# A change to a kernel

A Trainium2 kernel in raw Bass for eight cores. Each change is traced through the code before it is run; then its result is given, and at the end why.

## The inputs

From the reference program:

~~~python
kernel_name = 'mk_lm_tower_d2_tok_ids2048_r4_9e42ef'
~~~

The reference program's inputs, by name, type and shape, before any split over the cores:

~~~text
x: int32 [4, 512]
L0_tok_ts_w: float32 [129]
L0_tok_pos_w: float32 [1023]
L0_attn_wq_a: float32 [384, 512]
L0_attn_q_norm_w: float32 [384]
L0_attn_wq_b: float32 [3072, 384]
L0_attn_wkv_a: float32 [192, 512]
L0_attn_kv_norm_w: float32 [128]
L0_attn_wkv_b: float32 [4096, 128]
L0_attn_wo: float32 [512, 2048]
L0_ffn_w_gate_up: float32 [2816, 512]
L0_ffn_w_down: float32 [512, 1408]
L1_attn_wq: float32 [512, 512]
L1_attn_wk: float32 [512, 256]
L1_attn_wv: float32 [512, 256]
L1_attn_wo: float32 [512, 512]
L1_ffn_c_fc: float32 [512, 2048]
L1_ffn_c_proj: float32 [512, 2048]
~~~

## The kernel

This version passes the check below. Parts that the changes do not touch are left out, as marked.

~~~python
from contextlib import ExitStack
import numpy as np
import concourse.bass as bass
from concourse import mybir
F32 = mybir.dt.float32
F32R = mybir.dt.float32r
BF16 = mybir.dt.bfloat16
I32 = mybir.dt.int32
ALU = mybir.AluOpType
ACT = mybir.ActivationFunctionType
AX = mybir.AxisListType.X
P = 128
NCORES = 8
S = 512
D = 512
TT = S // P
NT = TT
KT = D // P
QT = TT // 2
NH = 16
LORA = 128
QLORA = 384
QK = QLORA // P
ROPE = 64
QKV0 = QLORA + LORA + ROPE
SCALE0 = float(LORA + ROPE) ** -0.5
INTER = 1408
# ... lines 28 to 30 left out
PAIRS, HALVES, HALF = NH // 2, NH, S // 2
# ... lines 32 to 37 left out
MAGIC = 12582912.0
W0_AHEAD = 4
C_ID, C_MASK, C_ROPEK, C_RQ1, C_RK1, C_OWN, C_N = 0, 128, 256, 768, 1024, 1280, 1282
C_ROPEQ, C_ALL = C_N, C_N + 2 * S
def constants(half):
    c = np.zeros((P, C_ALL), np.float32)
    r = np.arange(P)
    c[:, C_ID:C_ID + P] = np.eye(P)
    c[:, C_MASK:C_MASK + P] = np.where(r[None, :] <= r[:, None], 0.0, -1e30)
    pos = np.arange(S, dtype=np.float32)
    inv = (1.0 / 10000.0 ** (np.arange(0, ROPE, 2, dtype=np.float32) / ROPE)).astype(np.float32)
# ... lines 49 to 55 stand in the diff
    ang = (pos[:, None] * inv[None, :]).astype(np.float32)
    cos, sin = np.cos(ang), np.sin(ang)
    t = np.concatenate([np.repeat(cos, 2, 1), np.stack([-sin, sin], -1).reshape(S, HD)], 1)
    t = t.reshape(TT, P, 2 * HD)
    c[:, C_RK1:C_RK1 + TT * 2 * HD] = t.transpose(1, 0, 2).reshape(P, -1)
    t = t[QT * half:QT * (half + 1)] * SCALE1
    c[:, C_RQ1:C_RQ1 + QT * 2 * HD] = t.transpose(1, 0, 2).reshape(P, -1)
    c[:, C_OWN + half] = 1.0
    return c
S_TS, S_QN, S_KV, S_GRP, S_ID32, S_EXT, S_N = 0, 8, 11, 12, 13, 45, 61
def small_rows(ts_w, q_norm_w, kv_norm_w, following):
    c = np.zeros((P, S_N), np.float32)
    r = np.arange(P)
    c[:, S_TS:S_TS + PASSES] = np.repeat(ts_w[:BUCKETS].reshape(PASSES, BPP).T, P // BPP, axis=0)
    c[:, S_QN:S_QN + QK] = q_norm_w.reshape(QK, P).T
    c[:, S_KV] = kv_norm_w
    c[:, S_GRP] = r // 32
    c[:, S_ID32:S_ID32 + 32] = (r[:, None] % 32 == np.arange(32)[None, :])
    c[:, S_EXT:S_EXT + NT * 4] = np.concatenate([following.reshape(NT * 4, 32).T] * 4, 0).view(np.float32)
    return c
def tower_kernel(nc, a, out):
    ctx = ExitStack()
    with ctx:
        def sb(name, shape, dt=F32, c=ctx, side="left"):
            return c.enter_context(nc.sbuf_tensor(name, shape, dt, side=side))
        def sem(name, c=ctx):
            return c.enter_context(nc.semaphore(name))
# ... lines 83 to 88 left out
        PS = ctx.enter_context(nc.psum_tensor("PS", [P, 8, 512], F32))
        H = sb("H", [P, NT, D])
        CST = sb("CST", [P, C_N])
        IDB = sb("IDB", [P, P], BF16)
        MASKB = sb("MASKB", [P, P], BF16)
        STAT = sb("STAT", [P, TT, 6])
        MV = sb("MV", [P, TT, 2])
        NHALF = sb("NHALF", [P, 2 * TT])
# ... lines 97 to 100 left out
        ident = CST[:, C_ID:C_ID + P]
# ... lines 102 to 112 left out
        def barrier(eng, clears=False):
# ... lines 114 to 134 left out
        WQN = sb("WQN", [P, W0_AHEAD, QLORA], F32, arena_l, "right")
# ... lines 136 to 141 left out
        OPS = sb("OPS", [P, NOP, S], F32R, arena_h)
# ... lines 143 to 148 left out
        TRIG = sb("TRIG", [P, 2, S], F32, arena_h)
        PARTS = 2
        SPAN = 4 * S // PARTS
        with ExitStack() as ar:
            XB = sb("XB", [P, S], I32, ar)
            EXTF = sb("EXTF", [P, NT * 4], F32, ar)
            BITS = sb("BITS", [P, 2, 4 * S], I32, ar)
            EXB = sb("EXB", [P, 2, 4 * S], BF16, ar)
            MSK = sb("MSK", [P, PASSES, 4 * S], BF16, ar)
            POSW = sb("POSW", [P, S + D - P], F32, ar)
# ... lines 159 to 164 left out
            SQ = sb("SQ", [P, 2, QLORA + LORA], F32, ar)
# ... lines 166 to 168 left out
            KR = sb("KR", [P, 2, 2, ROPE], F32, ar)
            QL = sb("QL", [P, 2, QLORA], F32, ar)
            CN = sb("CN", [P, 2, LORA], F32, ar)
            KP = sb("KP", [P, 2, 2 * ROPE], F32, ar)
# ... lines 173 to 193 left out
        RAW_Q, RAW_C = PS[:, RAW_BANK, 0:QLORA], PS[:, RAW_BANK, QLORA:QLORA + LORA]
        RAW_K, KP_TURNED = PS[:, ROPE_BANK, 0:ROPE], PS[:, ROPE_BANK, P:2 * P]
        C_TURNED = PS[:, TURN_BANK0, QLORA:QLORA + LORA]
        def part(t, u, x):
# ... lines 198 to 213 left out
        def rope_weights(eng, p):
            eng.dma_start(WR[:, p % 2, :, :], a["wpe"][p].rearrange("(k p) c -> p k c", p=P)).then_inc(wr_loaded[p % 2], 16)
        def split_weights(eng, h):
# ... lines 217 to 222 left out
            eng.tensor_tensor(WL[:, u, :, :], WQ[:, u, :, :], WH[:, u, :, :].bitcast(F32), ALU.subtract)\
               .then_inc(wl_ready, 1)
        def split_rope_weights(eng, p):
# ... lines 226 to 231 left out
            eng.tensor_tensor(WRL[:, u, :, :], WR[:, u, :, :], WRH[:, u, :, :].bitcast(F32), ALU.subtract)\
               .then_inc(rl_ready, 1)
        def e_sync(eng):
# ... lines 235 to 237 left out
            eng.dma_start(POSW[:, :], bass.AP(a["pos_w"].tensor, 0, [[1, P], [1, S + D - P]])).then_inc(s_pos, 16)
# ... lines 239 to 241 left out
            for h in range(NH):
# ... lines 243 to 248 left out
                if h == 8:
# ... lines 250 to 252 left out
                    eng.dma_start(TRIG[:, :, :], a["consts"][:, C_ROPEQ:].rearrange("p (r n) -> p r n", r=2))\
                       .then_inc(trig_loaded, 16)
            eng.wait_ge(trig_loaded, 16)
        def e_pool(eng):
            eng.memset(NHALF[:, :], -0.5).then_inc(s_pre, 1)
            eng.memset(ONES[:, :], 1.0).then_inc(s_pre, 1)
            def value_low(n):
                eng.wait_ge(hi_ready, HIS * (n + 1))
                f = OPS[:, :, n * P:(n + 1) * P]
                eng.tensor_tensor(f[:, VLO, :], CN[:, n % 2, :], f[:, VH, :].bitcast(F32), ALU.subtract).then_inc(vlo_ready, 1)
# ... lines 263 to 265 left out
            def rms(n):
                eng.wait_ge(ssq_ready, 2 * n + 2)
                eng.tensor_scalar(MSQ[:, n, :], SSQ[:, n, :], 1e-6, 1.0, ALU.add, ALU.mult).then_inc(msq_ready, 1)
# ... lines 269 to 286 left out
        def e_act(eng):
            def exponent(n):
                if n >= 2:
                    eng.wait_ge(mask_ready, (n - 1) * PASSES)
                for x in range(PARTS):
                    eng.wait_ge(expo_ready, PARTS * n + x + 1)
                    eng.activation(part(EXB, n % 2, x), part(BITS, n % 2, x), ACT.Relu, bias=-127.0).then_inc(exb_ready, 1)
            def weights(*heads):
                for h in heads:
# ... lines 296 to 299 left out
                    eng.activation(flat(WQKE[:, u, :, :]), PS[:, QK_BANK, 0:QLORA], ACT.Copy).then_inc(wqk_sb, 1)
                    eng.wait_ge(wvo_ps, h + 1)
                    eng.activation(head_out_weights(h), PS[:, VO_BANK, :], ACT.Copy, scale=KVW).then_inc(wvo_sb, 1)
            def xnt(n):
# ... lines 304 to 306 left out
                eng.activation(flat(XNT[:, n % 2, :, :]), PS[:, XT_BANK0, :], ACT.Copy).then_inc(xt_ready, 1)
            def squares(n):
                eng.wait_ge(raw_ps, n + 1)
                eng.activation(SQ[:, n % 2, QLORA:], RAW_C, ACT.Square, scale=LORA ** -0.5,
                               accum_out=SSQ[:, n, 0:1]).then_inc(ssq_ready, 1)
                eng.activation(SQ[:, n % 2, 0:QLORA], RAW_Q, ACT.Square, scale=QLORA ** -0.5,
                               accum_out=SSQ[:, n, 1:2]).then_inc(ssq_ready, 1)
            def latents(n):
# ... lines 315 to 318 left out
                eng.activation(CN[:, n % 2, :], RAW_C, ACT.Copy, scale=RMS[:, n, 0:1]).then_inc(latent_ready, 1)
                eng.activation(QL[:, n % 2, :], RAW_Q, ACT.Copy, scale=RMS[:, n, 1:2]).then_inc(latent_ready, 1)
            def high(n):
                f = OPS[:, :, n * P:(n + 1) * P]
                eng.wait_ge(kt_ps, n + 1)
                eng.activation(f[:, KH, :], KP_TURNED, ACT.Copy).then_inc(hi_ready, 1)
                for k in range(QK):
                    eng.activation(f[:, QH + k, :], PS[:, TURN_BANK0, k * P:(k + 1) * P], ACT.Copy, scale=QNS[:, k:k + 1])\
                       .then_inc(hi_ready, 1)
                eng.activation(f[:, CH_, :], C_TURNED, ACT.Copy, scale=KVW).then_inc(hi_ready, 1)
                eng.activation(f[:, VH, :], CN[:, n % 2, :], ACT.Copy).then_inc(hi_ready, 1)
            eng.dma_start(XB[:, :], a["x"].to_broadcast([P, S])).then_inc(s_ids, 16)
# ... lines 331 to 365 left out
        def e_dve(eng):
            def table_parts():
                k = 0
                for part in range(3):
                    src = TSC if part == 0 else TSR[:, part - 1, :]
                    eng.tensor_copy(TSH[:, part, :], src).then_inc(s_tab, 1)
                    eng.wait_ge(s_tab, k + 1)
                    eng.tensor_copy(TSF[:, part, :], TSH[:, part, :]).then_inc(s_tab, 1)
                    eng.wait_ge(s_tab, k + 2)
                    k += 2
                    if part < 2:
                        eng.tensor_tensor(TSR[:, part, :], src, TSF[:, part, :], ALU.subtract).then_inc(s_tab, 1)
                        k += 1
                        eng.wait_ge(s_tab, k)
                for part in range(3):
                    eng.tensor_tensor(TAB[:, part, :, :], ID32.unsqueeze(1).to_broadcast([P, PASSES, 32]),
                                      TSF[:, part, :].unsqueeze(2).to_broadcast([P, PASSES, 32]), ALU.mult).then_inc(s_tab, 1)
            def expo(n):
                if n >= 2:
                    eng.wait_ge(exb_ready, PARTS * (n - 1))
                for r in range(4):
                    eng.tensor_scalar(BITS[:, n % 2, r * S:(r + 1) * S].bitcast(F32), XB[:, :], EXTF[:, 4 * n + r:4 * n + r + 1],
                                      None, ALU.subtract).then_inc(diff_ready, 1)
                for x in range(PARTS):
                    eng.wait_ge(diff_ready, 4 * n + 4 // PARTS * (x + 1))
                    b = part(BITS, n % 2, x)
                    eng.tensor_scalar(b, b, 1, 24, ALU.logical_shift_left, ALU.logical_shift_right).then_inc(expo_ready, 1)
            def masks(n, q0, q1):
                for q in range(q0, q1):
# ... lines 395 to 398 left out
                    eng.tensor_scalar(MSK[:, q, :], EXB[:, n % 2, :], GRP, float(BPP * q),
                                      ALU.subtract, ALU.is_equal).then_inc(mask_ready, 1)
            def add_pos(n):
# ... lines 402 to 404 left out
                eng.tensor_tensor(H[:, n, :], PS[:, n % 2, :], POSW[:, n * P:n * P + D], ALU.add).then_inc(h_ready, 1)
            def moments(n):
# ... lines 407 to 411 left out
                eng.tensor_scalar(LNS[:, LSQ, n:n + 1], MV[:, n, 1:2], 1e-5, None, ALU.add).then_inc(ln_var_ready, 1)
            def norm(n):
# ... lines 414 to 416 left out
                eng.tensor_scalar(XN[:, n % 2, :], H[:, n, :], MV[:, n, 0:1], LNS[:, LRSTD, n:n + 1], ALU.subtract, ALU.mult)\
                   .then_inc(xn_ready, 1)
            def rope_key(n):
# ... lines 420 to 425 left out
                ropek = CST[:, C_ROPEK + n * 2 * ROPE:C_ROPEK + (n + 1) * 2 * ROPE]
                eng.tensor_tensor(KR[:, u, 0, :], RAW_K, ropek[:, 0:ROPE], ALU.mult).then_inc(kr_done, 1)
                eng.tensor_tensor(KR[:, u, 1, 0:32], RAW_K[:, 32:64], ropek[:, ROPE:ROPE + 32], ALU.mult).then_inc(kr_done, 1)
                eng.tensor_tensor(KR[:, u, 1, 32:64], RAW_K[:, 0:32], ropek[:, ROPE + 32:2 * ROPE], ALU.mult).then_inc(kr_done, 1)
                eng.wait_ge(kr_done, n * 3 + 3)
                for r in range(2):
                    eng.tensor_tensor(KP[:, u, r * ROPE:(r + 1) * ROPE], KR[:, u, 0, :], KR[:, u, 1, :],
                                      ALU.add).then_inc(kp_ready, 1)
            def low(n):
                f = OPS[:, :, n * P:(n + 1) * P]
                eng.wait_ge(hi_ready, HIS * n + 1)
                eng.tensor_tensor(f[:, KLO, :], KP_TURNED, f[:, KH, :].bitcast(F32), ALU.subtract).then_inc(lo_ready, 1)
                eng.wait_ge(hi_ready, HIS * n + QK + 2)
                for k in range(QK):
                    eng.scalar_tensor_tensor(f[:, QLO + k, :], PS[:, TURN_BANK0, k * P:(k + 1) * P], QNS[:, k:k + 1],
                                             f[:, QH + k, :].bitcast(F32), ALU.mult, ALU.subtract).then_inc(lo_ready, 1)
                eng.scalar_tensor_tensor(f[:, CLO, :], C_TURNED, KVW, f[:, CH_, :].bitcast(F32),
                                         ALU.mult, ALU.subtract).then_inc(lo_ready, 1)
# ... lines 444 to 462 left out
            eng.tensor_copy(IDB[:, :], ident).then_inc(s_pre, 1)
# ... lines 464 to 489 left out
        def e_pe(eng):
# ... lines 491 to 503 left out
            def buckets(n, q0, q1):
                for q in range(q0, q1):
# ... lines 506 to 508 left out
                    for part in range(3):
                        for r in range(4):
                            mm = eng.matmul(PS[32 * r:32 * r + 32, n % 2, :], TAB[:, part, q, :],
                                            MSK[:, q, r * S:(r + 1) * S],
                                            start=(q == 0 and part == 0), stop=(q == PASSES - 1 and part == 2))
                    mm.then_inc(mask_used, 1)
            def xt(n):
# ... lines 516 to 520 left out
                for k in range(KT):
                    mm = eng.transpose(PS[:, XT_BANK0, k * P:(k + 1) * P], XN[:, n % 2, k * P:(k + 1) * P], ident)
                mm.then_inc(xt_ps, 1)
            def raw(n, *tiles):
                for k in tiles:
# ... lines 526 to 532 left out
                    eng.matmul(PS[:, RAW_BANK, :], XNT[:, n % 2, k, :], WA[:, k, 0:QLORA + LORA], start=(k == 0), stop=(k == KT - 1))
                    mm = eng.matmul(RAW_K, XNT[:, n % 2, k, :], WA[:, k, QLORA + LORA:], start=(k == 0), stop=(k == KT - 1))
                if k == KT - 1:
                    mm.then_inc(raw_ps, 1)
            def turn(n):
# ... lines 538 to 541 left out
                eng.transpose(KP_TURNED, KP[:, u, :], ident)
                eng.wait_ge(latent_ready, 2 * n + 2)
                eng.transpose(C_TURNED, CN[:, u, :], ident)
                for k in range(QK):
                    mm = eng.transpose(PS[:, TURN_BANK0, k * P:(k + 1) * P], QL[:, u, k * P:(k + 1) * P], ident)
# ... lines 547 to 590 left out
        CUT, RING = INTER // 2, 3
# ... lines 592 to 596 left out
        FW = sb("FW", [P, RING, CUT], F32, arena_q, "right")
# ... lines 598 to 600 left out
        fw_in = [sem("fw_in%d" % i) for i in range(RING)]
# ... lines 602 to 611 left out
        def ring_load(eng, i):
            if i >= RING:
                eng.wait_ge(fw_used, i - RING + 1)
            if i < T1:
                src = a["w_gate_up"].rearrange("(p t) k -> t p k", p=P)[i]
            elif i < NATURAL:
                t, c = divmod(i - T1, 2)
                src = a["w_down"].rearrange("(p t) k -> t p k", p=P)[t][:, c * CUT:(c + 1) * CUT]
            elif i < NATURAL + KT * 4:
                k, c = divmod(i - NATURAL, 4)
                src = a["w1T"][k * P:(k + 1) * P, c * CUT:(c + 1) * CUT]
            else:
                k = i - NATURAL - KT * 4
                src = a["w2T"][k * P:(k + 1) * P, :]
            eng.dma_start(FW[:, i % RING, 0:ring_cols(i)], src).then_inc(fw_in[i % RING], 16)
# ... lines 627 to 641 left out
            else:
                k = i - SUMS // 2
                src = a["c_projT"][k * P:(k + 1) * P, :]
            eng.dma_start(WVO[:, i % SRING, :], src).then_inc(gs_in[i % SRING], 16)
        def sum_act(eng, i):
            w = WVO[:, i % SRING, :]
            eng.wait_ge(gs_in[i % SRING], 16 * (i // SRING + 1))
            eng.activation(w, w, ACT.Abs, accum_out=GABS[:, i:i + 1]).then_inc(gs_used, 1)
        def head_pieces(h):
            if 1 <= h <= SCALE_AT:
                return range(PEAKS * (h - 1), PEAKS * h)
# ... lines 653 to 659 stand in the diff
                   for r in range(2) for c0, c1 in ((0, ROWS1), (ROWS1, ROWS1 + ROWS2))]
            if h == SCALE_AT + 1:
                eng.wait_ge(fw_scale, 2)
                for r in range(2):
                    eng.dma_start(scr[2 * r], FSC[:, r, 0:T1]).then_inc(fw_scr, 16)
                    eng.dma_start(scr[2 * r + 1], FSC[:, r, T1:]).then_inc(fw_scr, 16)
            if h == SCALE_AT + 2:
                eng.wait_ge(fw_scr, 64)
                eng.dma_start(SW[:, :], scale_scr[1:2].to_broadcast([P, ROWS1 + ROWS2])).then_inc(fw_rows, 16)
            if h == NH:
                eng.wait_ge(fw_mul, TURNED)
                eng.dma_start(SW[:, :], scale_scr[0:1].to_broadcast([P, ROWS1 + ROWS2])).then_inc(fw_rows, 16)
        def weight_peak(eng, i):
            eng.wait_ge(fw_in[i % RING], 16 * (i // RING + 1))
            ins = eng.tensor_reduce(FAM[:, i:i + 1], FW[:, i % RING, 0:ring_cols(i)], AX, ALU.max, apply_absolute_value=True)
# ... lines 675 to 690 left out
        def weight_mul(eng, i):
            w = FW[:, i % RING, 0:ring_cols(i)]
            eng.wait_ge(fw_in[i % RING], 16 * (i // RING + 1))
# ... lines 694 to 696 left out
        def weight_round(eng, i):
            eng.wait_ge(fw_mul, i - NATURAL + 1)
            eng.tensor_scalar(piece_rows(i)[1], FW[:, i % RING, 0:ring_cols(i)], MAGIC, MAGIC, ALU.add, ALU.subtract)\
               .then_inc(fw_used, 1)
        def head_muls(h):
            if h < MULS_AT:
                return range(0)
            return range(NATURAL + MULS * (h - MULS_AT), NATURAL + MULS * (h + 1 - MULS_AT))
        def weight_dve(eng, h, j):
            if h < SCALE_AT:
                weight_peak(eng, PEAKS * h + j)
            elif h == SCALE_AT and j == 0:
                weight_scales(eng)
            elif h > MULS_AT and j < MULS:
                weight_round(eng, head_muls(h - 1)[j])
        with ExitStack() as ar:
# ... lines 713 to 724 stand in the diff
            OTL = sb("OTL", [P, 2, S], F32R, ar)
            VOH = sb("VOH", [P, 2, D], F32R, ar)
            VOL = sb("VOL", [P, 2, D], F32R, ar)
        arena_q.close()
        arena_h.close()
        arena_w.close()
        WB = sb("WB", [P, KT, 2 * D])
        WO1 = sb("WO1", [P, KT, D])
        PIECE, PIECES = FF // 2, 4 * KT
        GRING = 3
# ... lines 735 to 753 left out
        def mean_dve(eng):
            eng.wait_ge(mean_ps, 1)
            sums = PS[:, 4, 0:SUMS].rearrange("p (w i) -> p w i", w=2)
            eng.tensor_reduce(WSUM[:, :], sums, AX, ALU.add).then_inc(mean_ready, 1)
# ... lines 758 to 761 left out
        def piece_round(eng, i):
# ... lines 763 to 766 left out
            eng.tensor_scalar(w, w, WSC[:, scale:scale + 1], MAGIC, ALU.mult, ALU.add).then_inc(piece_rounded, 1)
        def piece_cut(eng, i):
            w = GW[:, i % GRING, :]
            eng.wait_ge(piece_rounded, i + 1)
            eng.tensor_scalar(w, w, MAGIC - 1.0, MAGIC + 1.0, ALU.max, ALU.min).then_inc(piece_clipped, 1)
        def piece_out(eng, i):
            if i < PIECES // 2:
                q = CFQ[:, i // 2, (i % 2) * PIECE:(i % 2 + 1) * PIECE]
            else:
                k = 2 * (i - PIECES // 2)
# ... lines 777 to 802 stand in the diff
            return h + 1 + (part or 0)
        def weights_low(eng, h):
            u, (ready, count) = h % 2, vo_at(h)
# ... lines 806 to 811 stand in the diff
                        eng.wait_ge(wqk_out[u], 16 * (NH // 2))
                if h >= 2:
                    eng.wait_ge(wl_ready, h - 1)
                    head_weights(eng, h % 2, h)
                if h % 2 == 0 and h // 2 + 2 < PAIRS:
# ... lines 817 to 828 stand in the diff
                if h < VO_POOL:
                    weights_low(eng, h)
                for i in head_muls(h):
                    weight_mul(eng, i)
                if h + 2 < NH:
                    split_weights(eng, h + 2)
                if h % 2 == 0 and h // 2 + 2 < PAIRS:
                    split_rope_weights(eng, h // 2 + 2)
            for n in range(2):
                rstd_pool(eng, n, MV, f_moments_ready, f_var_ready, f_rstd_ready)
                fx_norm_pool(eng, n)
        def a_dve(eng):
            def query_low(h, u):
                eng.wait_ge(qn_hi, h + 1)
# ... lines 843 to 863 stand in the diff
                eng.tensor_reduce(NMX[:, u, i:i + 1], PS[:, bank, col:col + (i + 1) * P], AX, ALU.max, negate=True)\
                   .then_inc(max_ready, 1)
            def tile_recip(h, u, i):
                eng.wait_ge(p_ready, h * TT + i + 1)
                eng.reciprocal(RSUM[:, u, i:i + 1], SUM[:, u, i:i + 1]).then_inc(rs_ready, 1)
            def turned_low(h, u, i):
                eng.wait_ge(pt_hi, h * 3 + i)
                if i == 1:
                    eng.tensor_tensor(PTL[:, 0, 0:P], PS[:, PTB, 0:P], PTH[:, 0, 0:P].bitcast(F32), ALU.subtract)
                col = P if i == 1 else 0
                eng.tensor_tensor(PTL[:, 0:i + 1, i * P:(i + 1) * P],
                                  PS[:, PTB, col:col + (i + 1) * P].rearrange("p (k q) -> p k q", q=P),
                                  PTH[:, 0:i + 1, i * P:(i + 1) * P].bitcast(F32), ALU.subtract).then_inc(pt_ready, 1)
            def head_out(h, u, part=None):
                q = out_part(part)
                eng.wait_ge(ot_hi, out_count(h, part))
                eng.tensor_tensor(OTL[:, u, q], PS[:, QB, q], OTH[:, u, q].bitcast(F32), ALU.subtract).then_inc(ot_ready, 1)
            rope(0)
            rope_low(0)
            query_low(0, 0)
            rope(1)
            rope_low(1)
            tile_max(0, 0, 0)
            tile_max(0, 0, 1)
            for h in range(NH):
# ... lines 889 to 902 left out
                if h == 0:
                    rope_low(2)
                turned_low(h, u, 1)
                if more:
                    query_low(h + 1, 1 - u)
                if h >= VO_POOL:
                    weights_low(eng, h)
                weight_dve(eng, h, 3)
                turned_low(h, u, 2)
                for j in range(halves_by(h), halves_by(h + 1)):
                    rope(j)
                weight_dve(eng, h, 4)
# ... lines 915 to 925 stand in the diff
            for i in head_muls(NH - 1):
                weight_round(eng, i)
            fx_dve(eng, 0)
        def a_act(eng):
            def query_high(h, u):
                eng.wait_ge(qn_ps, h + 1)
# ... lines 932 to 939 stand in the diff
                    eng.activation(PTH[:, 0, 0:P], PS[:, PTB, 0:P], ACT.Copy)
                col = P if i == 1 else 0
                eng.activation(PTH[:, 0:i + 1, i * P:(i + 1) * P],
                               PS[:, PTB, col:col + (i + 1) * P].rearrange("p (k q) -> p k q", q=P), ACT.Copy).then_inc(pt_hi, 1)
            def tile_exp(h, u, i):
                bank, col = tile_at(u, i)
# ... lines 946 to 952 stand in the diff
            def out_high(h, u, part=None):
                q = out_part(part)
                eng.wait_ge(ot_ps, out_count(h, part))
                eng.activation(OTH[:, u, q], PS[:, QB, q], ACT.Copy).then_inc(ot_hi, 1)
            rope_high(0)
            query_high(0, 0)
            rope_high(1)
            for h in range(NH):
                u, more = h % 2, h + 1 < NH
                tile_exp(h, u, 0)
# ... lines 963 to 966 left out
                tile_exp(h, u, TT - 1)
# ... lines 968 to 980 left out
                for j in range(halves_by(h), halves_by(h + 1)):
# ... lines 982 to 985 left out
        def a_pe(eng):
# ... lines 987 to 993 left out
                    mm = split_product(PS[:, QB, :], (WH[:, u, k, :], WL[:, u, k, :]),
                                       (OPS[:, QH + k, :], OPS[:, QLO + k, :]), k == 0, k == QK - 1)
                mm.then_inc(qn_ps, 1)
            def query_rope(j):
                p, i = divmod(j, 2)
                q = slice(i * HALF, (i + 1) * HALF)
                eng.wait_ge(rl_ready, p + 1)
                for k in range(QK):
                    mm = split_product(rope_psum(j), (WRH[:, p % 2, k, :], WRL[:, p % 2, k, :]),
                                       (OPS[:, QH + k, q], OPS[:, QLO + k, q]), k == 0, k == QK - 1)
# ... lines 1004 to 1010 stand in the diff
                        eng.wait_ge(p_ready, h * TT - 1)
                elif i == 2:
                    if h:
                        eng.wait_ge(p_ready, h * TT)
                else:
                    eng.wait_ge(p_ready, h * TT + 2)
                for r in ((0, 1) if i == 1 else (i,)):
                    w = (r + 1) * P
                    t = slice(r * P, w)
                    bank, col = tile_at(u, r)
                    o = PS[:, bank, col:col + w]
                    split_product(o, (QNH[:, u, t], QNL[:, u, t]), (OPS[:, CH_, 0:w], OPS[:, CLO, 0:w]), True, False)
                    stack = QPS[:, 2 * (p % 2) + e, t]
                    eng.matmul(o, stack, OPS[:, KH, 0:w], start=False, stop=False)
                    eng.matmul(o, stack, OPS[:, KLO, 0:w], start=False, stop=False)
                    mm = eng.matmul(o[:, t], IDB[:, :], MASKB[:, :], start=False, stop=True)
                mm.then_inc(s_ps, 1)
            def turn(h, u, i):
                eng.wait_ge(pn_ready, h * TT + i + 1)
# ... lines 1030 to 1039 stand in the diff
                eng.wait_ge(pt_ready, h * 3 + (1 if part == 0 else 3))
                eng.wait_ge(qp_prod, ROTATIONS * halves_by(h + 1))
                tiles = range(tokens.stop // P)
                for k in tiles:
                    q = slice(max(tokens.start, k * P), tokens.stop)
                    mm = split_product(PS[:, QB, q], (OPS[:, VH, k * P:(k + 1) * P], OPS[:, VLO, k * P:(k + 1) * P]),
                                       (PTH[:, k, q], PTL[:, k, q]), k == 0, k == tiles[-1])
                mm.then_inc(ot_ps, 1)
            def project(h, u, tiles, part=None):
                eng.wait_ge(ot_ready, out_count(h, part))
                eng.wait_ge(*vo_at(h))
                for t in tiles:
                    q = slice(t * P, (t + 1) * P)
# ... lines 1053 to 1061 left out
            for h in range(NH):
# ... lines 1063 to 1075 left out
                for j in range(halves_by(h), halves_by(h + 1)):
                    eng.wait_ge(qn_ready, h + 2)
# ... lines 1078 to 1091 left out
        KT1 = sb("KT1", [P, KVH, S], F32R)
        VB = sb("VB", [P, TT, KVH, HD + 1], F32)
        BXT = sb("BXT", [P, TT, KT, P], F32)
# ... lines 1095 to 1131 left out
        def rstd_pool(eng, n, moments, s_moments, s_v, s_rstd, rows=(LSQ, LRSTD, LNM)):
            sq, rs, nm = (LNS[:, r, n:n + 1] for r in rows)
            eng.wait_ge(s_moments, 2 * n + 2)
            eng.tensor_scalar(sq, moments[:, n, 1:2], 1e-5, 1.0, ALU.add, ALU.mult).then_inc(s_v, 1)
# ... lines 1136 to 1142 left out
        def attention_residual(eng, t):
            eng.wait_ge(w_done, t + 1)
            eng.tensor_tensor(H[:, t, :], PS[:, t, :], H[:, t, :], ALU.add).then_inc(res_done, 1)
            eng.wait_ge(res_done, t + 1)
            moments_dve(eng, t, H, STAT, MV, f_moments_ready)
        def fx_norm_pool(eng, n):
            eng.wait_ge(f_rstd_ready, n + 1)
            eng.tensor_scalar(FXN[:, n, :], H[:, n, :], LNS[:, LNM, n:n + 1], LNS[:, LRSTD, n:n + 1], ALU.add, ALU.mult)\
               .then_inc(f_normed, 1)
        def fx_round_pool(eng, n):
            eng.wait_ge(f_step_ready, 2 * n + 2)
            eng.tensor_scalar(FXN[:, n, :], FXN[:, n, :], LNS[:, LRX, n:n + 1], MAGIC, ALU.mult, ALU.add).then_inc(f_rounded, 1)
        def fx_act(eng, n):
            eng.wait_ge(f_turned_ps, n + 1)
            eng.activation(flat(FXT[:, n, :, :]), PS[:, 0, :], ACT.Copy, bias=-MAGIC).then_inc(f_turned, 1)
# ... lines 1158 to 1164 left out
        def fx_pe(eng, n):
# ... lines 1166 to 1168 left out
            for k in range(KT):
                mm = eng.transpose(PS[:, 0, k * P:(k + 1) * P], FXN[:, n, k * P:(k + 1) * P], ident)
# ... lines 1171 to 1188 left out
        def key_low_dve(eng, n):
            eng.wait_ge(k_high, n + 1)
            k = STKK[:, :, :, :].rearrange("p h (x y) d -> p h x y d", y=2)
            for x in range(2):
                eng.tensor_tensor(k[:, :, x, 1, :], KS[:, :].rearrange("p (h d) -> p h d", d=HD),
                                  k[:, :, x, 0, :].bitcast(F32), ALU.subtract).then_inc(k_low, 1)
        def own_tokens_dve(eng):
            own, other = CST[:, C_OWN:C_OWN + 1], CST[:, C_OWN + 1:C_OWN + 2]
            eng.wait_ge(k_turned, NT)
            eng.tensor_scalar(QXT[:, :, :, :], BXT[:, QT:, :, :], other, None, ALU.mult).then_inc(q_own_ready, 1)
            eng.wait_ge(q_own_ready, 1)
            eng.scalar_tensor_tensor(QXT[:, :, :, :], BXT[:, 0:QT, :, :], own, QXT[:, :, :, :], ALU.mult, ALU.add)\
               .then_inc(q_own_ready, 1)
        def key_sum_pool(eng, n):
# ... lines 1203 to 1205 left out
            eng.tensor_tensor(KS[:, :], KA[:, :], KB[:, :], ALU.add).then_inc(k_rotated, 1)
        def key_norm_pool(eng, n):
# ... lines 1208 to 1210 left out
            eng.tensor_scalar(BXN[:, n % 2, :], H[:, n, :], LNS[:, KNM, n:n + 1], LNS[:, KRSTD, n:n + 1],
                              ALU.add, ALU.mult).then_inc(k_normed, 1)
        def key_inputs_act(eng, n):
            eng.wait_ge(k_turned_ps, n + 1)
            eng.activation(flat(BXT[:, n, :, :]), PS[:, KEY_BANK[n], :], ACT.Copy).then_inc(k_turned, 1)
        def key_values_act(eng, n):
            eng.wait_ge(k_rotations, 3 * n + 3)
            eng.activation(VB[:, n, :, 0:HD], PS[:, KEY_BANK[n], KC:].rearrange("p (h d) -> p h d", d=HD), ACT.Copy).then_inc(k_values_ready, 1)
        def key_high_act(eng, n):
# ... lines 1220 to 1224 left out
            eng.activation(k[:, :, :, 0, :], src.unsqueeze(2).to_broadcast([P, KVH, 2, HD]), ACT.Copy).then_inc(k_high, 1)
        def key_turned_act(eng, n):
            for c in range(KVH // 4):
                eng.wait_ge(k_stack_ps, 2 * n + c + 1)
                eng.activation(KT1[:, 4 * c:4 * c + 4, n * P:(n + 1) * P],
                               PS[:, KTB[c], :].rearrange("p (g q) -> p g q", q=P), ACT.Copy).then_inc(k_stacked, 1)
        def key_inputs_pe(eng, n):
# ... lines 1232 to 1237 left out
            for k in range(KT):
                mm = eng.transpose(PS[:, KEY_BANK[n], k * P:(k + 1) * P], BXN[:, n % 2, k * P:(k + 1) * P], ident)
# ... lines 1240 to 1247 left out
        def key_turn_pe(eng, n):
# ... lines 1249 to 1252 left out
            for c in range(KVH // 4):
                for k in range(4):
                    mm = eng.transpose(PS[:, KTB[c], k * P:(k + 1) * P],
                                       STKK[:, 4 * c + k, :, :].rearrange("p x d -> p (x d)").bitcast(F32), ident)
# ... lines 1257 to 1268 left out
        def f_dve(eng):
# ... lines 1270 to 1281 left out
            def hidden(n, u):
# ... lines 1283 to 1293 left out
                eng.tensor_scalar(HR[:, u, :], HM[:, u, :], FS[:, u, V_RH:V_RH + 1], MAGIC, ALU.mult, ALU.add)\
                   .then_inc(f_hidden_rounded, 1)
            def residual(n, u):
# ... lines 1297 to 1300 left out
                eng.tensor_tensor(H[:, n, :], H[:, n, :], FO[:, :], ALU.add).then_inc(f_out_added, 1)
# ... lines 1302 to 1363 left out
        def f_act(eng):
# ... lines 1365 to 1371 left out
            def hidden_turned(n, u, *pieces):
                if n >= 2:
                    eng.wait_ge(f_down_ps, n - 1)
                for c in pieces:
                    k0, k1 = 4 * c, min(4 * c + 4, IT)
                    eng.wait_ge(f_hidden_ps, HTURNS * n + c + 1)
                    eng.activation(flat(HT[:, u, k0:k1, :]), PS[:, HT_BANK[c], 0:(k1 - k0) * P], ACT.Copy, bias=-MAGIC)\
# ... lines 1379 to 1408 left out
        def f_pe(eng):
# ... lines 1410 to 1422 left out
            def turn(n, u, *pieces):
# ... lines 1424 to 1426 left out
                for c in pieces:
# ... lines 1428 to 1431 left out
                    for k in range(4 * c, min(4 * c + 4, IT)):
                        mm = eng.transpose(PS[:, HT_BANK[c], k % 4 * P:(k % 4 + 1) * P], HR[:, u, k * P:(k + 1) * P], ident)
# ... lines 1434 to 1476 left out
        with ExitStack() as ar:
# ... lines 1478 to 1482 left out
            PE1 = sb("PE1", [P, 3, 2, S], F32, ar)
            PT1 = sb("PT1", [P, 3, 2, S], F32, ar)
# ... lines 1485 to 1509 left out
        def b_dve(eng):
# ... lines 1511 to 1524 left out
            def query_sum(t):
                eng.wait_ge(b_rotations, 3 * t + 3)
                eng.tensor_tensor(RS[:, t, :], RA, RB, ALU.add).then_inc(b_rotated, 1)
            def low(t, g):
                eng.wait_ge(b_high, 2 * t + g + 1)
                h = slice(g * NH // 2, (g + 1) * NH // 2)
                r = RS[:, t, :].rearrange("p (h d) -> p h d", d=HD)[:, h, :]
                eng.tensor_tensor(STK[:, h, 2:4, :], r.unsqueeze(2).to_broadcast([P, NH // 2, 2, HD]),
                                  STK[:, h, 0:2, :].bitcast(F32), ALU.subtract).then_inc(b_low, 1)
            def own_rows():
                eng.wait_ge(own_rows_ready, 1)
                eng.scalar_tensor_tensor(HP, H[:, QT:, :], CST[:, C_OWN + 1:C_OWN + 2], HP, ALU.mult, ALU.add)\
# ... lines 1537 to 1581 left out
        def b_act(eng):
            def high(t, g):
# ... lines 1584 to 1586 left out
                h = slice(g * NH // 2, (g + 1) * NH // 2)
                r = RS[:, t, :].rearrange("p (h d) -> p h d", d=HD)[:, h, :]
                eng.activation(STK[:, h, 0:2, :], r.unsqueeze(2).to_broadcast([P, NH // 2, 2, HD]), ACT.Copy).then_inc(b_high, 1)
            def stacks(t, g):
                for c in range(QCHUNKS // 2 * g, QCHUNKS // 2 * (g + 1)):
                    i = QCHUNKS * t + c
                    eng.wait_ge(b_stack_ps, i + 1)
                    eng.activation(QT1[:, 4 * c:4 * c + 4, t * P:(t + 1) * P],
                                   PS[:, 5 + i % 3, :].rearrange("p (g q) -> p g q", q=P), ACT.Copy).then_inc(b_stacked, 1)
            key_inputs_act(eng, 3)
            eng.activation(HP, H[:, 0:QT, :], ACT.Copy, scale=CST[:, C_OWN:C_OWN + 1]).then_inc(own_rows_ready, 1)
# ... lines 1598 to 1611 left out
            def exps(m):
# ... lines 1613 to 1615 left out
                for r in range(2):
                    eng.activation(PE1[:, m % 3, r, :], PS[:, 2 * (m % 2) + r, :], ACT.Exp,
                                   bias=NM1[:, m % 3, r:r + 1]).then_inc(b_exp_ready, 1)
            def turned(m):
# ... lines 1620 to 1622 left out
                eng.activation(PT1[:, m % 3, 1, :], PS[:, 5, :], ACT.Copy).then_inc(b_turned1, 1)
# ... lines 1624 to 1630 left out
            for t in range(QT):
                eng.wait_ge(b_out_ps, t + 1)
                eng.activation(flat(AOT[:, t % 2, :, :]), PS[:, 4 + t, :], ACT.Copy).then_inc(b_out_turned, 1)
# ... lines 1634 to 1638 left out
        def b_pe(eng):
            def stacks(t):
                for c in range(QCHUNKS):
# ... lines 1642 to 1646 left out
                    for k in range(4):
                        mm = eng.transpose(PS[:, 5 + i % 3, k * P:(k + 1) * P],
                                           STK[:, 4 * c + k, :, :].rearrange("p x d -> p (x d)").bitcast(F32), ident)
# ... lines 1650 to 1674 left out
            def turn(m):
# ... lines 1676 to 1679 left out
                for r in range(2):
                    for c in range(TT):
                        mm = eng.transpose(PS[:, 4 + r, c * P:(c + 1) * P], PE1[:, m % 3, r, c * P:(c + 1) * P], ident)
                mm.then_inc(b_turned_ps, 1)
            def values(m):
# ... lines 1685 to 1689 left out
                for r in range(2):
                    for c in range(TT):
                        mm = eng.matmul(PS[:, 6 + m % 2, r * (HD + 1):(r + 1) * (HD + 1)],
                                        PT1[:, m % 3, r, c * P:(c + 1) * P], VB[:, c, hp, :],
                                        start=(c == 0), stop=(c == TT - 1))
# ... lines 1695 to 1702 left out
            for t in range(QT):
                eng.wait_ge(b_out_ready, UN - 1 + t)
                for k in range(KT):
                    mm = eng.transpose(PS[:, 4 + t, k * P:(k + 1) * P], AO[:, t, k * P:(k + 1) * P], ident)
# ... lines 1707 to 1734 left out
        def g_dve(eng):
            def residual(t):
                eng.wait_ge(b_project_ps, t + 1)
                eng.tensor_tensor(prow(t), PS[:, OUT_BANK[t], :], prow(t), ALU.add).then_inc(b_residual_added, 1)
# ... lines 1739 to 1741 left out
            def norm(n):
                eng.wait_ge(g_rstd_ready, n + 1)
                eng.tensor_scalar(GXN[:, n, :], prow(n), GMV[:, n, 0:1], LNS[:, LRSTD, n:n + 1],
                                  ALU.subtract, ALU.mult).then_inc(g_normed, 1)
            def low(n):
                eng.wait_ge(g_high, n + 1)
                eng.tensor_tensor(GXL[:, n, :], PS[:, XT_BANK[n], :], GXH[:, n, :].bitcast(F32), ALU.subtract).then_inc(g_low, 1)
# ... lines 1749 to 1754 left out
            def rounded(n, c):
                eng.wait_ge(g_square_ready, CHUNKS * n + c + 1)
                q = slice(c * 512, (c + 1) * 512)
                eng.tensor_scalar(GQ[:, n, q], GR1[:, n, q], MAGIC, MAGIC, ALU.add, ALU.subtract).then_inc(g_steps_ready, 1)
# ... lines 1759 to 1762 left out
            def fin(n):
                eng.wait_ge(g_scale_parts, 4 * n + 4)
                eng.wait_ge(g_down_ps, n + 1)
                eng.scalar_tensor_tensor(prow(n), PS[:, PROJ_BANK[n], :], GV[:, n, G_ST:G_ST + 1], prow(n), ALU.mult, ALU.add)\
# ... lines 1767 to 1809 left out
        def g_act(eng):
            def high(n):
                eng.wait_ge(g_turned_ps, n + 1)
                eng.activation(GXH[:, n, :], PS[:, XT_BANK[n], :], ACT.Copy).then_inc(g_high, 1)
# ... lines 1814 to 1821 left out
            def turned(c):
                eng.wait_ge(g_steps_ps, c + 1)
                dst, src = turned_copy(0, c)
                eng.activation(dst, src, ACT.Copy).then_inc(g_steps_turned[0], 1)
# ... lines 1826 to 1844 left out
        def g_pe(eng):
            def xt(n):
                eng.wait_ge(g_normed, n + 1)
                for k in range(KT):
                    mm = eng.transpose(PS[:, XT_BANK[n], k * P:(k + 1) * P], GXN[:, n, k * P:(k + 1) * P], ident)
# ... lines 1850 to 1959 left out
NAMES = {"L0_attn_wq_b": "wq_b", "L0_attn_wkv_b": "wkv_b", "L0_ffn_w_gate_up": "w_gate_up"}
def layouts(inputs):
    g = {v: np.ascontiguousarray(inputs[k]) for k, v in NAMES.items()}
    x = np.asarray(inputs["x"])
    def columns_reversed(w):
        return np.ascontiguousarray(np.asarray(w)[:, ::-1])
    def rows_reversed(w):
        return np.ascontiguousarray(np.asarray(w)[::-1])
    small = [np.asarray(inputs[k]) for k in ("L0_tok_ts_w", "L0_attn_q_norm_w", "L0_attn_kv_norm_w")]
    g["pos_w"] = rows_reversed(inputs["L0_tok_pos_w"])
# ... lines 1970 to 1976 stand in the diff
    g["wqkv"] = rows_reversed(np.concatenate([inputs["L1_attn_wq"], inputs["L1_attn_wk"], inputs["L1_attn_wv"]], 1))
    g["wo1"] = columns_reversed(inputs["L1_attn_wo"])
    g["c_fc"] = rows_reversed(inputs["L1_ffn_c_fc"])
    g["c_projT"] = columns_reversed(np.asarray(inputs["L1_ffn_c_proj"]).T)
    cores = []
    for core in range(NCORES):
        own = dict(g)
        seq = x[core // 2]
        own["consts"] = constants(core % 2)
        own["x"] = np.ascontiguousarray(seq[None, ::-1])
        own["small"] = small_rows(*small, np.concatenate([seq[1:], seq[-1:]]))
        cores.append(own)
    return cores
def kernel(**inputs):
# ... lines 1991 to 2001 left out
    rows = np.concatenate([r.results[c]["out_0"][:, ::-1] for c in range(NCORES)], 0)
    return rows.reshape(NCORES // 2, S, D)
~~~

## The check

Each version is built for the chip and then run in the instruction-level simulator with its race detector on. The run must end, and the outputs must be finite and agree with the reference within bounds. A version can fail by a data race, a semaphore race, a deadlock, NaN or inf, wrong values, a read of memory that it has not written, or a refusal by the build. The simulator fills memory that was never written with NaN and refuses most reads of bytes that still belong to an earlier tile.

## Change 1, to the kernel above

~~~diff
--- before.py
+++ after.py
@@ -49,7 +49,7 @@
     ang = (pos[:, None] * inv[None, :]).astype(np.float32)
     cos, sin = np.cos(ang), np.sin(ang)
     c[:, C_ROPEQ:C_ROPEQ + S] = np.concatenate([cos] * 4, 1).T
-    c[:, C_ROPEQ + S:C_ALL] = np.concatenate([sin, -sin] * 2, 1).T
+    c[:, C_ROPEQ + S:C_ALL] = np.concatenate([sin, sin, -sin, -sin], 1).T
     k = np.concatenate([cos, cos, -sin, sin], 1).reshape(TT, P, 2 * ROPE)
     c[:, C_ROPEK:C_ROPEK + TT * 2 * ROPE] = k.transpose(1, 0, 2).reshape(P, -1)
     inv = (1.0 / 10000.0 ** (np.arange(0, HD, 2, dtype=np.float32) / HD)).astype(np.float32)
@@ -653,7 +653,8 @@
             return head_muls(h - 1)
         def weight_sync(eng, h):
             for i in head_pieces(h):
-                ring_load(eng, i)
+                if i >= RING:
+                    ring_load(eng, i)
             for i in head_sums(h - 1):
                 sum_load(eng, i)
             scr = [scale_scr[r:r + 1, c0:c1].rearrange("o (p t) -> (o p) t", p=P)
@@ -713,12 +714,13 @@
             QNH = sb("QNH", [P, 2, S], F32R, ar)
             QNL = sb("QNL", [P, 2, S], F32R, ar)
             QPC = sb("QPC", [P, HALF], F32, ar)
-            QPF = sb("QPF", [P, HALF], F32, ar)
+            QPF = sb("QPF", [P, 2, HALF], F32R, ar)
+            QPH = sb("QPH", [P, 2, HALF], F32R, ar)
             QPS = sb("QPS", [P, 4, S], F32R, ar)
             NMX = sb("NMX", [P, 2, TT], F32, ar)
             SUM = sb("SUM", [P, 2, TT], F32, ar)
             RSUM = sb("RSUM", [P, 2, TT], F32, ar)
-            PR = sb("PR", [P, TT, S], F32, ar)
+            PR = sb("PR", [P, TT * (TT + 1) // 2 * P], F32, ar)
             PTH = sb("PTH", [P, TT, S], F32R, ar)
             PTL = sb("PTL", [P, TT, S], F32R, ar)
             OTH = sb("OTH", [P, 2, S], F32R, ar)
@@ -777,26 +779,36 @@
                 q = flat(CPQ[:, k:k + 2, :])
             eng.wait_ge(piece_clipped, i + 1)
             eng.activation(q, GW[:, i % GRING, :], ACT.Copy, bias=-MAGIC).then_inc(piece_used, 1)
-        qn_hi = sem("qn_hi"); qp_prod = sem("qp_prod"); qp_sum = sem("qp_sum"); qp_hi = sem("qp_hi")
-        qn_ready = sem("qn_ready"); qp_ready = sem("qp_ready")
+        qn_hi = sem("qn_hi"); qp_prod = sem("qp_prod"); qp_sum = sem("qp_sum"); qp_hi = sem("qp_hi"); qp_low = sem("qp_low")
+        qn_ready = sem("qn_ready"); qp_moved = [sem("qp_moved0"), sem("qp_moved1")]
         s_ps = sem("s_ps"); max_ready = sem("max_ready"); p_ready = sem("p_ready"); rs_ready = sem("rs_ready")
         pn_ready = sem("pn_ready"); pt_ps = sem("pt_ps"); pt_hi = sem("pt_hi"); pt_ready = sem("pt_ready")
         ot_ps = sem("ot_ps")
         ot_ready = sem("ot_ready"); ot_hi = sem("ot_hi"); vo_hi = sem("vo_hi")
         vo_ready = [sem("vo_ready_pool"), sem("vo_ready_vector")]; w_done = sem("w_done"); res_done = sem("res_done")
         SB, PTB, QB = 4, 6, 7
-        HALF_AHEAD, ROTATIONS = 3, 5
+        HALF_AHEAD, ROTATIONS, MOVES = 3, 3, 8
         def tile_at(u, i):
             return (SB + 1 - u, 0) if i == 2 else (SB + u, P if i == 1 else 0)
         def rope_psum(j):
             return PS[:, 1 + j if j < HALF_AHEAD else QB, 0:HALF]
         def halves_by(h):
             return min(HALVES, HALF_AHEAD + h)
-        def rope_stack(j, e):
+        def probs(i):
+            return PR[:, i * (i + 1) // 2 * P:(i + 1) * (i + 2) // 2 * P]
+        def rope_move(eng, j):
             p, i = divmod(j, 2)
-            return QPS[:, 2 * (p % 2) + e, i * HALF:(i + 1) * HALF]
-        def rows_of(e):
-            return slice(e * ROPE, (e + 1) * ROPE)
+            eng.wait_ge(qp_low, j + 1)
+            if p >= 2:
+                eng.wait_ge(s_ps, 3 * (2 * p - 2))
+            for y, part in enumerate((QPH, QPF)):
+                for e in range(2):
+                    for x in range(2):
+                        to, r = y * ROPE + x * ROPE // 2, x * ROPE + e * ROPE // 2
+                        eng.dma_start(QPS[to:to + ROPE // 2, 2 * (p % 2) + e, i * HALF:(i + 1) * HALF].bitcast(F32),
+                                      part[r:r + ROPE // 2, j % 2, :].bitcast(F32)).then_inc(qp_moved[i], 16)
+        def rope_ready(eng, j):
+            eng.wait_ge(qp_moved[j % 2], 16 * MOVES * (j // 2 + 1))
         def out_part(part):
             return slice(0, S) if part is None else slice(part * HALF, (part + 1) * HALF)
         def out_count(h, part):
@@ -806,6 +818,10 @@
             eng.wait_ge(vo_hi, h + 1)
             eng.tensor_tensor(VOL[:, u, :], head_out_weights(h), VOH[:, u, :].bitcast(F32), ALU.subtract).then_inc(ready, 1)
         def a_sync(eng):
+            for i in range(RING):
+                ring_load(eng, i)
+            for j in range(HALF_AHEAD - 1):
+                rope_move(eng, j)
             for h in range(NH):
                 if h == 2:
                     for u in range(2):
@@ -817,12 +833,13 @@
                     eng.wait_ge(rl_ready, h // 2 + 1)
                     rope_weights(eng, h // 2 + 2)
                 weight_sync(eng, h)
+                if HALF_AHEAD - 1 <= h + 1 < HALVES:
+                    rope_move(eng, h + 1)
             weight_sync(eng, NH)
         def a_pool(eng):
             def normalise(h, u, i):
                 eng.wait_ge(rs_ready, h * TT + i + 1)
-                eng.tensor_scalar(PR[:, i, 0:(i + 1) * P], PR[:, i, 0:(i + 1) * P], RSUM[:, u, i:i + 1],
-                                  1.0, ALU.mult, ALU.mult).then_inc(pn_ready, 1)
+                eng.tensor_scalar(probs(i), probs(i), RSUM[:, u, i:i + 1], 1.0, ALU.mult, ALU.mult).then_inc(pn_ready, 1)
             for h in range(NH):
                 for i in range(TT):
                     normalise(h, h % 2, i)
@@ -843,21 +860,22 @@
                 eng.tensor_tensor(QNL[:, u, :], PS[:, QB, :], QNH[:, u, :].bitcast(F32), ALU.subtract).then_inc(qn_ready, 1)
             def rope(j):
                 q = slice((j % 2) * HALF, (j % 2 + 1) * HALF)
+                full = QPF[:, j % 2, :].bitcast(F32)
                 eng.wait_ge(qp_ps, j + 1)
                 if j:
-                    eng.wait_ge(qp_ready, 2 * j)
+                    eng.wait_ge(qp_sum, j)
+                if j >= 2:
+                    rope_ready(eng, j - 2)
                 eng.tensor_tensor(QPC[:, :], rope_psum(j), TRIG[:, 0, q], ALU.mult).then_inc(qp_prod, 1)
-                for r in range(0, P, ROPE // 2):
-                    other = r ^ (ROPE // 2)
-                    eng.tensor_tensor(QPF[other:other + ROPE // 2, :], rope_psum(j)[r:r + ROPE // 2, :],
-                                      TRIG[r:r + ROPE // 2, 1, q], ALU.mult).then_inc(qp_prod, 1)
+                for r in (0, ROPE):
+                    eng.tensor_tensor(full[ROPE - r:2 * ROPE - r, :], rope_psum(j)[r:r + ROPE, :],
+                                      TRIG[r:r + ROPE, 1, q], ALU.mult).then_inc(qp_prod, 1)
                 eng.wait_ge(qp_prod, ROTATIONS * (j + 1))
-                eng.tensor_tensor(QPF[:, :], QPF[:, :], QPC[:, :], ALU.add).then_inc(qp_sum, 1)
+                eng.tensor_tensor(full, full, QPC[:, :], ALU.add).then_inc(qp_sum, 1)
             def rope_low(j):
-                eng.wait_ge(qp_hi, 2 * j + 2)
-                for e in range(2):
-                    eng.tensor_tensor(rope_stack(j, e)[rows_of(1 - e), :], QPF[rows_of(e), :],
-                                      rope_stack(j, e)[rows_of(e), :].bitcast(F32), ALU.subtract).then_inc(qp_ready, 1)
+                eng.wait_ge(qp_hi, j + 1)
+                eng.tensor_tensor(QPF[:, j % 2, :], QPF[:, j % 2, :].bitcast(F32), QPH[:, j % 2, :].bitcast(F32),
+                                  ALU.subtract).then_inc(qp_low, 1)
             def tile_max(h, u, i):
                 bank, col = tile_at(u, i)
                 eng.wait_ge(s_ps, h * 3 + max(i, 1))
@@ -915,11 +933,11 @@
                 if not more:
                     head_out(h, u, 0)
                 turned_low(h, u, 3)
-                for j in range(halves_by(h), halves_by(h + 1)):
-                    rope_low(j)
                 if more:
                     tile_max(h + 1, 1 - u, 0)
                     tile_max(h + 1, 1 - u, 1)
+                for j in range(halves_by(h), halves_by(h + 1)):
+                    rope_low(j)
             for t in range(2):
                 attention_residual(eng, t)
             head_out(NH - 1, 1, 1)
@@ -932,8 +950,9 @@
                 eng.activation(QNH[:, u, :], PS[:, QB, :], ACT.Copy).then_inc(qn_hi, 1)
             def rope_high(j):
                 eng.wait_ge(qp_sum, j + 1)
-                for e in range(2):
-                    eng.activation(rope_stack(j, e)[rows_of(e), :], QPF[rows_of(e), :], ACT.Copy).then_inc(qp_hi, 1)
+                if j >= 2:
+                    rope_ready(eng, j - 2)
+                eng.activation(QPH[:, j % 2, :], QPF[:, j % 2, :].bitcast(F32), ACT.Copy).then_inc(qp_hi, 1)
             def turned_high(h, u, i):
                 eng.wait_ge(pt_ps, h * 3 + i)
                 if i == 1:
@@ -946,7 +965,7 @@
                 if i == 0 and h:
                     eng.wait_ge(pt_ps, h * 3)
                 eng.wait_ge(max_ready, h * TT + max(i, 1) + 1)
-                eng.activation(PR[:, i, 0:(i + 1) * P], PS[:, bank, col:col + (i + 1) * P], ACT.Exp,
+                eng.activation(probs(i), PS[:, bank, col:col + (i + 1) * P], ACT.Exp,
                                bias=NMX[:, u, i:i + 1], accum_out=SUM[:, u, i:i + 1]).then_inc(p_ready, 1)
             def weights_high(h, u):
                 eng.activation(VOH[:, u, :], head_out_weights(h), ACT.Copy).then_inc(vo_hi, 1)
@@ -1004,7 +1023,7 @@
                 mm.then_inc(qp_ps, 1)
             def scores(h, u, i):
                 p, e = divmod(h, 2)
-                eng.wait_ge(qp_ready, 2 * (2 * p + (1 if i == 1 else 2)))
+                rope_ready(eng, 2 * p + (0 if i == 1 else 1))
                 if i == 1:
                     eng.wait_ge(qn_ready, h + 1)
                     if h:
@@ -1030,10 +1049,10 @@
                 if 3 * h + i > 1:
                     eng.wait_ge(pt_ready, h * 3 + i - 1)
                 if i == 1:
-                    eng.transpose(PS[:, PTB, 0:P], PR[:, 0, 0:P], ident)
+                    eng.transpose(PS[:, PTB, 0:P], probs(0), ident)
                 col = P if i == 1 else 0
                 for k in range(i + 1):
-                    mm = eng.transpose(PS[:, PTB, col + k * P:col + (k + 1) * P], PR[:, i, k * P:(k + 1) * P], ident)
+                    mm = eng.transpose(PS[:, PTB, col + k * P:col + (k + 1) * P], probs(i)[:, k * P:(k + 1) * P], ident)
                 mm.then_inc(pt_ps, 1)
             def values(h, part=None):
                 tokens = out_part(part)
@@ -1970,7 +1989,8 @@
     g["woT"] = columns_reversed(np.asarray(inputs["L0_attn_wo"]).T)
     g["waT"] = rows_reversed(np.concatenate([inputs["L0_attn_wq_a"], inputs["L0_attn_wkv_a"]], 0).T)
     wpe = np.asarray(inputs["L0_attn_wq_b"]).reshape(NH, LORA + ROPE, QLORA)[:, LORA:]
-    g["wpe"] = np.ascontiguousarray(wpe.reshape(NH // 2, 2 * ROPE, QLORA).transpose(0, 2, 1))
+    wpe = wpe.reshape(NH // 2, 2, 2, ROPE // 2, QLORA).transpose(0, 4, 2, 1, 3)
+    g["wpe"] = np.ascontiguousarray(wpe.reshape(NH // 2, QLORA, 2 * ROPE))
     g["w1T"] = rows_reversed(np.asarray(inputs["L0_ffn_w_gate_up"]).T)
     g["w_down"] = rows_reversed(inputs["L0_ffn_w_down"])
     g["w2T"] = columns_reversed(np.asarray(inputs["L0_ffn_w_down"]).T)
~~~

### Trace

1. The hunks, in order.
   - `constants`: sine rows become `[sin, sin, -sin, -sin]`.
   - `weight_sync`: skips pieces below `RING`.
   - Tiles: `QPF` becomes two F32R slots, `QPH` is new, `PR` is packed.
   - Semaphores: `qp_ready` gives way to `qp_low` and `qp_moved[2]`; `ROTATIONS` 5 to 3, `MOVES` 8.
   - `probs`, `rope_move` and `rope_ready` are new.
   - `a_sync`: early ring loads, and moves 0 and 1, then one move per trip.
   - `normalise`, `tile_exp` and `turn` use `probs`.
   - `rope`, `rope_low` and `rope_high` are rewritten; `rope_low` now follows the two `tile_max` calls.
   - `scores` waits on `rope_ready`.
   - `wpe`: new column order.

2. Space. `QPF` goes from 256\*4 = 1024 to 2048 bytes (+1024). `QPH` adds 2048. `PR` goes from 4\*512\*4 = 8192 to 10\*128\*4 = 5120 (-3072). The sum of changes is 0 bytes. Semaphores grow by two; the total is in left-out lines.

3. Row order. `wpe.reshape(NH//2, 2, 2, 32, QLORA).transpose(0, 4, 2, 1, 3)` gives columns (x, e, r), so PSUM row = 64x + 32e + r. Cosine has period 32 in the rows, so it fits. With r = 0, `full[64:128]` = rows 0:64 times sin, which is x0\*sin into the x = 1 rows. With r = 64, `full[0:64]` = rows 64:128 times -sin. Adding `QPC` gives x0 cos - x1 sin and x1 cos + x0 sin. Both inputs start at the same partition, one is in PSUM and one in SBUF, and both starts are multiples of 64: legal.

4. Does the move put the rows where the key expects them? Source `r` = 64x + 32e and `to` = 64y + 32x. For e = 1, x = 1, y = 1: source 96:128 of `QPF` goes to rows 96:128 of stack `2*(p%2)+1`. Each stack holds high in rows 0:64 and low in 64:128, each in order (x, r). Formerly head 1 had high and low exchanged. `KP` writes the same key into both 64-row halves (`for r in range(2)`), so exchanging halves leaves the sum unchanged. The old (x, r) order within a head is kept.

5. Rotation counts. `rope` increments `qp_prod` once for the cosine and twice in `for r in (0, ROPE)`: 3, equal to `ROTATIONS`. j = 0 waits 3, j = 15 waits 48. `values` waits `ROTATIONS * halves_by(h + 1)`, 12 at h = 0, the products of ropes 0 to 3. This still guards bank `QB`.

6. Is `QPC` or `QPF` overwritten too soon? The old wait `qp_ready, 2*j` is gone. `QPC` is last read by the sum of j-1, covered by `wait_ge(qp_sum, j)`. `QPF[j%2]` is last read by move j-2, covered by `rope_ready(eng, j - 2)`. That move waited for `qp_low >= j-1`, behind `qp_hi`, so ACT's read is also over. `QPH[j%2]` is rewritten by `rope_high` behind the same wait. `rope_low` writes `QPF` in place only after `qp_hi >= j+1`, which follows ACT's read. No gap.

7. Does the move itself wait enough? `qp_low >= j+1` follows the DVE write of `QPF`, and through `qp_hi` the ACT write of `QPH`. The stack is last read by pair p-2, heads 2p-4 and 2p-3. Scores add 3 to `s_ps` per head, so `3*(2p-2)` is complete through head 2p-3: j = 4 waits 6, j = 15 waits 36 (heads 0 to 11). The reads by `KH` and `KLO` matmuls precede the marked matmul.

8. Can partial DMA increments satisfy the wait? Each move issues 2\*2\*2 = 8 copies of 16, total 128. The Trainium skill on DMA warns that two transfers sharing a semaphore can pass a wait early through the later one's increments. Here a wait is placed only at multiples of 128, when all eight are complete. Move j+2 on the same semaphore needs `qp_low >= j+3`, hence rope j+2, hence `rope_ready(j)` already met. The next batch therefore cannot fill this batch's count. Values reach 1024 on each.

9. Coverage of moves. Prelude: 0, 1. `2 <= h+1 < 16` gives moves 2 at h = 1, 3 at h = 2, up to 15 at h = 14. All 16 occur once. `scores` with i = 1 covers tokens 0:256 and waits for move 2p; i = 2, 3 wait for move 2p+1. Head 15 waits for 14 and 15, so no move is left unobserved.

10. Does the sync queue form a cycle? At start ring loads 0 to 2 wait for nothing. Move 0 needs `rope_low(0)`, move 1 needs `rope_low(1)`; `rope(1)` needs no move. `rope(2)` needs move 0. `rope(h+3)` in DVE trip h needs move h+1 from sync trip h, which needs `rope_low(h+1)` from DVE trip h-2. At h = 12, `rope(15)` needs move 13, whose `s_ps` wait is 30, heads 0 to 9. The chain runs backwards.

11. `weight_sync(h)` stands before the move. The sizes imply 22 + 8 = 30 natural pieces and 27 turned ones, consistent with five peaks over six heads and three multiplies over nine. Sync trip 2 then loads pieces 5 to 9, the last waiting `fw_used >= 7`, peak 6 in DVE trip 1. Move 3 after it serves `scores(2)` tiles 2 and 3. Their exact place in PE is left out, but i = 2 waits `p_ready >= 8`, all exponentials of head 1. In the multiply phase sync trip h+1 waits for rounds of DVE trip h, and move h+2 behind it again serves tiles 2 and 3 of head h+1 at the earliest. Moving `rope_low(h+3)` behind `tile_max(h+1)` creates no cycle: those scores need at most `rope_low(h+1)`.

12. Early ring loads. Pieces 0, 1, 2 are loaded once, at the start, and skipped at h = 1; piece 3 waits `fw_used >= 1`. The old trip 1 had passed only printed waits such as `rl_ready >= 1` and not the `h == 2` wait for `wqk_out`. The phase boundary that frees `FW`'s bytes is in left-out lines.

13. Packed `PR`. `probs(0..3)` are columns 0:128, 128:384, 384:768, 768:1280, disjoint, widths (i+1)\*128. The `pt_ps >= 3h` wait guards rewriting at tile 0. Slices `k*P` for k up to i stay inside.

14. Are dtypes legal? The Trainium skill on DMA says a float32r destination always casts and a cast needs the GpSimd queue. Both sides of the copies are bitcast to F32, so none occurs on sync. The bits were already rounded, since `rope_high` and `rope_low` write F32R tiles. Whether the build objects to an F32R matmul operand filled by an F32 copy is not shown.

15. Weighing. No printed wait is missing, and row order, counts and bytes agree. The riskiest access is the reuse of `QPF`/`QPH` slots under DMA reads, closed by `rope_ready(eng, j - 2)`. Residual doubt lies in the dtype rule for `QPS` and the early `FW` loads. The forecast is a pass.

Verdict before the run: it passes the check (chance of passing: 80 in 100).

### Result

The version passed the check. It also gave the right result on a Trainium2 chip.

## Why change 1 passed

A near version failed with a semaphore race:

~~~text
SemaphoreRace: PE (I-4263) waits for semaphore $186 qp_ready >= 128, which can be met by SP (I-200) (incremented it to 16), SP (I-201) (incremented it to 32), SP (I-202) (incremented it to 48), SP (I-203) (incremented it to 64), SP (I-204) (incremented it to 80), SP (I-205) (incremented it to 96), SP (I-206) (incremented it to 112), SP (I-207) (incremented it to 128) and also by SP (I-203) (incremented it to 64), SP (I-204) (incremented it to 80), SP (I-205) (incremented it to 96), SP (I-206) (incremented it to 112), SP (I-207) (incremented it to 128), SP (I-209) (incremented it to 144), SP (I-210) (incremented it to 160), SP (I-211) (incremented it to 176): on hardware the wait may pass aft [cut]
~~~

From that version to this one (the hunks that bear on the fault; 3 others are left out):

~~~diff
--- before.py
+++ after.py
@@ -952,5 +952,5 @@
                 eng.wait_ge(qp_sum, j + 1)
                 if j >= 2:
-                    rope_ready(eng, j - 1)
+                    rope_ready(eng, j - 2)
                 eng.activation(QPH[:, j % 2, :], QPF[:, j % 2, :].bitcast(F32), ACT.Copy).then_inc(qp_hi, 1)
             def turned_high(h, u, i):
@@ -1024,5 +1024,5 @@
             def scores(h, u, i):
                 p, e = divmod(h, 2)
-                rope_ready(eng, 2 * p + (1 if i == 1 else 2))
+                rope_ready(eng, 2 * p + (0 if i == 1 else 1))
                 if i == 1:
                     eng.wait_ge(qn_ready, h + 1)
~~~

The easiest place to break is the count of the row moves. `rope_move` issues eight `dma_start` copies, each adding 16. In `a_sync`, moves 0 and 1 are separated only by `eng.wait_ge(qp_low, j + 1)`, which says nothing about move 0's copies having landed.

The near version put both moves on `qp_ready`. Its message shows PE's wait for 128 met by I-200 to I-207, or by I-203 to I-207 plus I-209 to I-211: five and three increments of 16. The waiting line is likely the one in `scores`, `2 * p + (1 if i == 1 else 2)`, which gives 128 for head 0. Three copies of move 0 could then be missing.

Here `.then_inc(qp_moved[i], 16)` sends neighbouring moves to different semaphores. Move j+2 shares one with move j, but it needs `qp_low >= j + 3`. That follows `rope(j + 2)`, which first runs `rope_ready(eng, j - 2)` with its own index, so all eight copies of move j have landed. Each wait is for `16 * MOVES * (j // 2 + 1)`, a whole number of moves.

The rule is in the message and on the Trainium skill's DMA page: two DMAs in flight on one semaphore can fill each other's count.

The trace in hindsight. The forecast was right. Step 8 decided it with its second argument: move j+2 cannot start before move j is complete. Its first argument, that a wait at a multiple of 128 is met only "when all eight are complete", does not hold alone: the near version's failing wait was also for 128. It left implicit that move j+1 is the dangerous neighbour, held off by the other semaphore. The result settles step 14's doubt about F32 copies feeding F32R matmul operands, and step 12's doubt about the early `FW` loads. It also settles the space and semaphore totals that step 2 could not form. Step 11's piece schedule and its position of the moves in the PE order, and step 12's phase boundary, rested on left-out lines.

To carry over. When a change has several DMA batches announced by cumulative counts, check, for each count that is waited for, that the increments of a later batch on the same semaphore are ordered after that wait or after the increments it counts; a wait on the data's producer alone does not show that.
